# A change to a kernel

A Trainium2 kernel in raw Bass. Each change is traced through the code before it is run; then its result is given, and at the end why.

## The inputs

From the reference program:

~~~python
kernel_name = 'mk_xattn_seq_d4_seqx_r8_5ddc14'
~~~

The reference program's inputs, by name, type and shape:

~~~text
x: float32 [4, 256, 256]
ctx_2048: float32 [4, 256, 256]
mask_BxS2_bf1: bool [4, 256]
mask_BxS2_ik0: int32 [4, 256]
mask_Bx1xSxS2_ff0: float32 [4, 1, 256, 256]
L0_xattn_ln1_scale: float32 [256]
L0_xattn_ln1_offset: float32 [256]
L0_xattn_wq1: float32 [256, 2048]
L0_xattn_bq1: float32 [2048]
L0_xattn_wk1: float32 [256, 2048]
L0_xattn_bk1: float32 [2048]
L0_xattn_wv1: float32 [256, 2048]
L0_xattn_bv1: float32 [2048]
L0_xattn_wo1: float32 [2048, 256]
L0_xattn_bo1: float32 [256]
L0_xattn_bias_k1: float32 [1, 1, 16, 128]
L0_xattn_bias_v1: float32 [1, 1, 16, 128]
L0_xattn_ln2_scale: float32 [256]
L0_xattn_ln2_offset: float32 [256]
L0_xattn_wq2: float32 [256, 2048]
L0_xattn_bq2: float32 [2048]
L0_xattn_wk2: float32 [256, 2048]
L0_xattn_bk2: float32 [2048]
L0_xattn_wv2: float32 [256, 2048]
L0_xattn_bv2: float32 [2048]
L0_xattn_wo2: float32 [2048, 256]
L0_xattn_bo2: float32 [256]
L0_xattn_bias_k2: float32 [1, 1, 16, 128]
L0_xattn_bias_v2: float32 [1, 1, 16, 128]
L0_xattn_ln_mlp_scale: float32 [256]
L0_xattn_ln_mlp_offset: float32 [256]
L0_xattn_w_fc1: float32 [256, 1024]
L0_xattn_b_fc1: float32 [1024]
L0_xattn_w_fc2: float32 [1024, 256]
L0_xattn_b_fc2: float32 [256]
L1_xattn_ln1_w: float32 [256]
L1_xattn_ln1_b: float32 [256]
L1_xattn_q_w: float32 [256, 256]
L1_xattn_q_b: float32 [256]
L1_xattn_k_w: float32 [256, 256]
L1_xattn_k_b: float32 [256]
L1_xattn_v_w: float32 [256, 256]
L1_xattn_v_b: float32 [256]
L1_xattn_cproj_w: float32 [256, 256]
L1_xattn_cproj_b: float32 [256]
L1_xattn_ln2_w: float32 [256]
L1_xattn_ln2_b: float32 [256]
L1_xattn_fc_w: float32 [256, 1024]
L1_xattn_fc_b: float32 [1024]
L1_xattn_proj_w: float32 [1024, 256]
L1_xattn_proj_b: float32 [256]
L2_xattn_q_w: float32 [256, 256]
L2_xattn_q_b: float32 [256]
L2_xattn_kv_w: float32 [256, 512]
L2_xattn_kv_b: float32 [512]
L2_xattn_out_w: float32 [256, 256]
L2_xattn_out_b: float32 [256]
L2_xattn_postnorm_w: float32 [256]
L2_xattn_mlp_w1: float32 [256, 1024]
L2_xattn_mlp_b1: float32 [1024]
L2_xattn_mlp_w2: float32 [1024, 256]
L2_xattn_mlp_b2: float32 [256]
L3_xattn_Wq: float32 [256, 256]
L3_xattn_bq: float32 [256]
L3_xattn_Wk: float32 [256, 64]
L3_xattn_bk: float32 [64]
L3_xattn_Wv: float32 [256, 64]
L3_xattn_bv: float32 [64]
L3_xattn_Wo: float32 [256, 256]
L3_xattn_bo: float32 [256]
L3_xattn_gamma: float32 [256]
L3_xattn_beta: float32 [256]
~~~

## The kernel

This version passes the check below. Parts that the changes do not touch are left out, as marked.

~~~python
import math
from contextlib import ExitStack
import concourse.bass as bass
from concourse import mybir
F32 = mybir.dt.float32
F32R = mybir.dt.float32r
BF16 = mybir.dt.bfloat16
ALU = mybir.AluOpType
ACT = mybir.ActivationFunctionType
AX = mybir.AxisListType
NB = 4
TOK = 256
# ... lines 13 to 30 left out
def f32(ap):
    return ap.bitcast(F32)
# ... lines 33 to 55 left out
NROW = len(ROWS)
# ... lines 57 to 83 left out
def mm3(pe, o, wh, wl, xh, xl, first, last, skip=False):
    pe.matmul(o, wh, xh, start=first, stop=False, skip_group_check=skip)
    pe.matmul(o, wh, xl, start=False, stop=False, skip_group_check=skip)
    return pe.matmul(o, wl, xh, start=False, stop=last, skip_group_check=skip)
def ln_stats(dve, w, S, tag, k, src, scr, rms=False):
# ... lines 89 to 99 left out
def ln_rsqrt(pool, w, S, tag, k, scr, eps, neghalf, rms=False):
# ... lines 101 to 109 left out
def ln_norm(dve, w, S, tag, k, src, scr, rms=False):
# ... lines 111 to 167 left out
        self.S = Sems(nc, top)
# ... lines 169 to 191 left out
    S, r, p = c.S, k % 4, PIECES[k]
# ... lines 193 to 210 left out
    S, w = c.S, c.act_w
# ... lines 212 to 227 left out
    S, w = c.S, c.dve_w
# ... lines 229 to 236 left out
    S, w = c.S, c.pool_w
# ... lines 238 to 265 left out
NORMS = {0: [(2, "stats")], 1: [(2, "norm")], 3: [(2, "turn"), (2, "scale"), (3, "stats")],
         4: [(2, "parts"), (3, "norm")], 5: [(3, "turn"), (3, "scale")], 6: [(3, "parts")]}
def mlp_turn(c, s, b):
    S, w = c.S, c.pe_w
# ... lines 270 to 280 left out
    S, dve, w, m, scr = c.S, c.dve, c.dve_w, s.m, s.scr(c, b)
# ... lines 282 to 301 left out
def mlp_sp(c, s, prev, nxt):
    sp, w, S = c.sp, c.sp_w, c.S
    before_end(c, w, prev)
    sp.dma_start(s.b2[:], c.dram["rows"][s.row]).then_inc(S["ld_b2"], 16)
# ... lines 306 to 314 left out
    S, pe, w, m = c.S, c.pe, c.pe_w, s.m
# ... lines 316 to 333 left out
    S, act, w, m = c.S, c.act, c.act_w, s.m
# ... lines 335 to 342 left out
    S, dve, w, I = c.S, c.dve, c.dve_w, 16 * s.m + i
# ... lines 344 to 346 left out
def mlp_pe(c, s, prev, nxt):
    S, pe, w, m = c.S, c.pe, c.pe_w, s.m
# ... lines 349 to 372 left out
    for i in range(17):
# ... lines 374 to 380 left out
        for b, x in NORMS.get(i, ()):
            if x == "turn":
# ... lines 383 to 390 left out
    S, act, w, m = c.S, c.act, c.act_w, s.m
# ... lines 392 to 407 left out
    S, dve, w, m = c.S, c.dve, c.dve_w, s.m
# ... lines 409 to 435 left out
    S, pool, w, m = c.S, c.pool, c.pool_w, s.m
# ... lines 437 to 466 left out
    S = c.S
# ... lines 468 to 478 left out
AHEAD = {114: [(0, "stats")], 115: [(0, "norm")], 116: [(0, "turn"), (0, "scale")], 118: [(0, "parts")],
         119: [(1, "stats")], 120: [(1, "norm")], 121: [(1, "turn"), (1, "scale")], 127: [(1, "parts")]}
# ... lines 481 to 499 left out
def attn_sp(c, s):
    S, sp, w, dram = c.S, c.sp, c.sp_w, c.dram
# ... lines 502 to 520 left out
    sp.dma_start(s.bo[:], dram["rows"][ROWS["bo0"]]).then_inc(S["ld_bo"], 16)
    for t in range(NI + 4):
# ... lines 523 to 530 left out
        if t == 48:
            w.wait_ge(S["pool_xb"], 4)
            sp.dma_start(s.bo[:], dram["rows"][ROWS["bo1"]]).then_inc(S["ld_bo"], 16)
def attn_pe(c, s, nxt):
    S, pe, w = c.S, c.pe, c.pe_w
# ... lines 536 to 621 left out
    for t in range(NI + 4):
# ... lines 623 to 640 left out
        for b, x in AHEAD.get(t, ()):
            if x == "turn":
# ... lines 643 to 646 left out
    S, act, w = c.S, c.act, c.act_w
# ... lines 648 to 716 left out
def attn_dve(c, s, nxt):
    S, dve, w = c.S, c.dve, c.dve_w
# ... lines 719 to 758 left out
    def values_less(m):
        vb = s.VB[:].rearrange("p (a b) -> p a b", a=2)
        w.wait_ge(S["pe_v"], m + 1)
        w.wait_ge(S["pool_u"], m + 1)
        dve.tensor_tensor(vb, vb, s.U[:, m % 3, 0].unsqueeze(1).broadcast_to([128, 2, 256]), ALU.add
# ... lines 764 to 828 left out
            if k not in ON_POOL:
                piece_dve(c, k)
        if t == NI + 3:
            mlp_low(c, nxt, 0)
        if t >= 4 and (t - 4) % 16 == 15:
            residual((t - 4) // 16)
        if 3 <= t < NI + 3:
            heads_out(t - 3)
        if 2 <= t < NI + 2:
            probs(t - 2)
        if t // 16 < 7:
            n = t // 16 + 1
            if t % 16 == 7:
                stats(n)
            if t % 16 == 8:
                norm(n)
            if t % 16 == 10:
                scaled(n)
            if t % 16 == 11:
                tokens_low(n)
        if t == 62:
            key_biases(1)
        for b, x in AHEAD.get(t, ()):
            mlp_ahead_dve(c, nxt, b, x)
def attn_pool(c, s, nxt):
    S, pool, w = c.S, c.pool, c.pool_w
    def rsqrt(n):
        ln_rsqrt(pool, w, S, "ln", n, s.scr, 1e-5, c.neghalf)
    def out_bias(n):
        b = n % 4
        w.wait_ge(S["ln_xn"], n + 1)
        w.wait_ge(S["ld_bo"], 16 * (n // 4 + 1))
        for t in range(2):
            m = pool.tensor_tensor(c.X[:, 2 * b + t, :], c.X[:, 2 * b + t, :], s.bo[:], ALU.add)
        m.then_inc(S["pool_xb"])
    def key_column(i):
        a, b, h = dec(i)
        w.wait_ge(S["pe_s"], i - 1)
        w.wait_ge(S["dve_bk"], a + 1)
        pool.tensor_copy(s.KT[:, i % 2, :, 256:258], f32(s.BK[:, h])).then_inc(S["pool_kcol"])
    def value_rows(m):
        w.wait_ge(S[f"ld_u{m % 3}"], 16 * (m // 3 + 1))
        pool.tensor_tensor(s.U[:, m % 3, 0], s.U[:, m % 3, 0], s.U[:, m % 3, 1], ALU.subtract).then_inc(S["pool_u"])
    def probs(i):
        r = i % 4
        w.wait_ge(S["dve_rl"], i + 1)
        for t in range(2):
            m = pool.tensor_scalar(s.E[:, i % 3, t, 0:256], s.E[:, i % 3, t, 0:256], s.rl[:, r, t:t + 1], None,
                                   ALU.mult)
        m.then_inc(S["pool_p"])
    rsqrt(0)
    key_column(0)
    value_rows(0)
    out_bias(0)
    for t in range(NI + 4):
        if t + 1 < NI:
            key_column(t + 1)
        for place in range(2):
            for k in pieces_at(t, place):
                if k in ON_POOL:
                    piece_pool(c, k)
        if t < NI:
            probs(t)
        if t % 2 == 0 and t // 2 + 1 < NI // 2:
            value_rows(t // 2 + 1)
        if t // 16 < 7:
            if t % 16 == 7:
                rsqrt(t // 16 + 1)
            if t % 16 == 11:
                out_bias(t // 16 + 1)
        for b, x in AHEAD.get(t, ()):
            if x == "stats":
                mlp_rsqrt(c, nxt, b)
def attn_end(c, w):
    S = c.S
    w.wait_ge(S["pe_w"], NI)
    w.wait_ge(S["act_split"], 92)
    w.wait_ge(S["act_ot"], NI)
    split_done(S, w, 92)
    w.wait_ge(S["dve_x"], 8)
# ... lines 909 to 917 stand in the diff
               "pv": (16, 16, 32), "os": (16, 16, 32), "g": (16, 32, 32)}
IN_MLP = {1: {0: ["mask"], 4: ["maskrow"], 6: ["k0", "k1", "kh", "kl"], 7: ["v0", "v1", "va", "k_out", "mask_out"],
              8: ["stats"], 9: ["norm"], 10: ["turn", "scale"], 11: ["th", "tl", "res"], 12: ["q0", "q1", "qh", "ql"],
              13: ["q_out", "stats+"], 14: ["norm+"]},
          2: {0: ["mask"], 4: ["maskrow"], 6: ["k0", "k1", "kh", "kl"], 7: ["v0", "v1", "va", "k_out", "mask_out"],
              9: ["turn", "th", "tl", "res"], 10: ["q0", "q1", "qh", "ql"], 11: ["q_out", "x0", "x1", "xh", "xl"],
              12: ["x_out", "v2", "v3", "vb"]},
          3: {3: ["mask"], 6: ["k0", "kh", "kl"], 7: ["v0", "v1", "va", "k_out"], 8: ["maskparts"],
              9: ["turn", "th", "tl", "res"], 10: ["q0", "q1", "qh", "ql"], 11: ["q_out"]}}
# ... lines 927 to 945 stand in the diff
              2: {2: [(0, "stats")], 5: [(0, "norm")], 8: [(0, "turn"), (0, "scale")], 11: [(0, "parts")],
                  14: [(1, "stats")], 17: [(1, "norm")], 20: [(1, "turn"), (1, "scale")], 23: [(1, "parts")]}}
PIECES_AT = {1: {}, 2: {1: 96, 4: 97, 7: 98, 10: 99}, 3: {}}
class Heads:
    def __init__(self, c, l, sl, n_x, Y, above):
        self.above = above
        self.l, self.W, self.n_x, self.Y = l, c.W[sl], n_x, Y
        self.nh, self.d, self.nkv = nh, d, nkv = {1: (16, 16, 16), 2: (16, 16, 16), 3: (32, 8, 8)}[l]
        self.nkt = nkt = 4 if l == 2 else 2
        self.NK = 128 * nkt
        self.units = nkt // 2
        self.G, self.L = GROUP[l], LAG[l]
        self.NR, self.NV = RING[l]
        self.P, self.KP = nh // 2, nkv if l == 3 else nkv // 2
        self.N = NB * self.P
        self.WD = WIDTH[l]
        self.TB = 2 * self.P * self.units // self.WD
        self.T = NB * self.TB
        self.four = 4 * self.units // self.WD
        self.R = 3 * d + (0 if l == 3 else 1)
        self.rep, self.rp = nh // nkv, 2 if l == 3 else 1
        self.nm_t = 2 if l != 3 else 1
        self.ch = 16 + {1: 2, 2: 5, 3: 8}[l]
        self.o = {n: sum(k[:l - 1]) for n, k in TILE_COUNTS.items()}
        self.SB, self.STB, self.OB, self.MB, self.RB, self.PB = c.B[1:3], c.B[3:5], c.B[0], c.B[5], c.B[6], c.B[7]
        self.n_po = 2 * (nh // 16)
        self.qh, self.ql, self.kh, self.kl = (c.stage[:, n, :].bitcast(F32R).rearrange("p (a b) -> p a b", a=2)
                                              for n in range(4))
        self.Q, self.K, self.V = {}, {}, {}
    def take_batch(self, j):
        self.main = self.main if self.Q else self.c_tiles()
        sb = self.main
        if j < self.NR:
            self.Q[j] = sb("Q", [128, self.P, 256], F32R)
            self.K[j] = sb("K", [128, self.KP, self.NK], F32R)
        self.V[j] = sb("V", [128, self.nkt, self.nkv, 32])
    def take_first(self, c):
        self.c_tiles = c.tiles
        self.rest = sb = c.tiles()
        self.take_batch(0)
        if self.l == 3:
            self.M3, self.MT = sb("M3", [128, 2, 2, 256]), sb("MT", [128, 2, 2, 256])
            self.MTh, self.MTl = sb("MTh", [128, 2, 512], F32R), sb("MTl", [128, 2, 512], F32R)
        else:
            self.mask = c.dram[f"mask{self.l}"]
            self.mraw = sb("mraw", [128, 2, 256], self.mask.dtype, self.above)
            self.mrow = sb("mrow", [128, 2, self.NK], F32R, self.above)
        if self.l == 2:
            self.xh, self.xl = sb("xh", [128, 2, 256], F32R), sb("xl", [128, 2, 256], F32R)
        self.vb, self.ob = sb("vb", [128, 256], F32, self.above), sb("ob", [128, 256], F32, self.above)
        self.qbs = sb("qbs", [128, 2], F32, self.above)
    def take_rest(self, c):
        for j in range(1, max(self.NR, self.NV)):
            self.take_batch(j)
        sb = self.main
        self.NPT = KEPT[self.l]
        self.PT = [sb("PT", [128, self.nkt, 256]) for _ in range(self.NPT)]
        self.nm = sb("nm", [128, 4, self.G, 2])
        self.np = sb("np", [128, 2, 2, 2, self.G // 2, 2], F32R)
        self.rows = sb("rows", [128, 2, 128], F32R)
        if self.l == 3:
            self.Em = sb("Em", [128, 4, 256], BF16)
        if self.l == 3:
            self.identR = sb("identR", [128, 128], F32R)
        sb = self.rest
        self.OS = sb("OS", [128, 2, self.nh // 4, 256])
        self.On = sb("On", [128, 2, 256])
        self.rl = sb("rl", [128, 2, self.nh], F32, self.above)
        self.OTh, self.OTl = sb("OTh", [128, 2, 256], F32R), sb("OTl", [128, 2, 256], F32R)
        if self.l == 3:
            self.gam, self.bet = sb("gam", [128, 256]), sb("bet", [128, 256])
            self.Yo = sb("Yo", [128, 2, 2, 256])
    def x_bank(self, b):
        return self.MB if b else self.PB
    def all(self, n):
        return TILE_COUNTS[n][self.l - 1]
    def chosen(self, b, steps):
        steps = [(b + (x[-1] == "+") - (x[-1] == "-"), x.rstrip("+-")) for x in steps]
        return [(b, x) for b, x in steps if b < NB]
    def during(self, i):
# ... lines 1026 to 1033 left out
    def posts_at(self, n):
        b, k = divmod(n - self.L - sum(MEET[self.l]) + 1, self.TB)
        if self.l == 3 and b == 3 and k in POSTS_LAST:
            return 3, POSTS_LAST[k]
        return (b - 1, POSTS[self.l].get(k, ())) if 0 < b < NB else (0, ())
# ... lines 1039 to 1056 left out
    def turns_at(self, n):
        g, r = divmod(n - TURN[self.l] + 1, self.G * self.units // self.WD)
# ... lines 1059 to 1067 left out
    S = c.S
# ... lines 1069 to 1093 left out
def prep_bank_free(s, w, S, b, x):
# ... lines 1095 to 1097 left out
        before = order[order.index(x) - 1]
    elif b:
        before, k, b = HELD[l][min(b - 1, 1)][-1], k - 1, b - 1
# ... lines 1101 to 1107 left out
    elif before == "v":
        w.wait_ge(S["v0"], k + 1)
    elif before == "w":
        w.wait_ge(S["v1"], b + 1)
# ... lines 1112 to 1115 left out
def heads_prep_sp(c, s, b, x):
    S, sp, w, dram, l = c.S, c.sp, c.sp_w, c.dram, s.l
# ... lines 1118 to 1123 left out
    def spread(P, rows, dst, n, sem):
        for y in range(2):
            at = slice(64 * y + n, 64 * y + n + 3 * d - 2, 3)
            src = P[64 * y:64 * y + 64] if rows == 128 else P[0:64, 0, :]
            sp.dma_start(f32(dst[at]), f32(src)).then_inc(S[sem], 16)
    if x == "mask" and l == 3:
# ... lines 1130 to 1134 left out
    elif x == "mask":
        if b >= 2:
            w.wait_ge(S["mask_row"], s.pk(b) - 1)
        sp.dma_start(s.mraw[:, j, :], s.mask[b]).then_inc(S[f"ld_mask{j}"], 16)
        if b == 0:
            sp.dma_start(s.vb[:], dram["rows"][ROWS[f"vb{l}"]]).then_inc(S["ld_vb"], 16)
            sp.dma_start(s.ob[:], dram["rows"][ROWS[f"ob{l}"]]).then_inc(S["ld_ob"], 16)
    if x == "mask" and l == 3 and b == 0:
        sp.dma_start(s.vb[:], dram["rows"][ROWS[f"vb{l}"]]).then_inc(S["ld_vb"], 16)
        sp.dma_start(s.ob[:], dram["rows"][ROWS[f"ob{l}"]]).then_inc(S["ld_ob"], 16)
    elif x == "mask_out":
# ... lines 1146 to 1150 left out
    elif x == "q_out":
        slot_free("q")
        w.wait_ge(S["hq"], s.pk(b) + 1)
        spread(s.qh, 128, s.Q[r], 0, "dma_hq")
        spread(s.qh, 128, s.Q[r], 1, "dma_hq")
        w.wait_ge(S["lq"], s.pk(b) + 1)
        spread(s.ql, 128, s.Q[r], 2, "dma_lq")
    elif x == "k_out":
        slot_free("k")
        rows, K = 64 if l == 3 else 128, s.K[r][:, :, 0:256]
        w.wait_ge(S["hk"], s.pk(b) + 1)
        spread(s.kh, rows, K, 0, "dma_hk")
        spread(s.kh, rows, K, 2, "dma_hk")
        w.wait_ge(S["lk"], s.pk(b) + 1)
        spread(s.kl, rows, K, 1, "dma_lk")
    elif x == "x_out":
        slot_free("k")
        K = s.K[r][:, :, 256:512]
        w.wait_ge(S["hx"], b + 1)
        spread(s.xh, 128, K, 0, "dma_hx")
        spread(s.xh, 128, K, 2, "dma_hx")
        w.wait_ge(S["lx"], b + 1)
        spread(s.xl, 128, K, 1, "dma_lx")
def heads_prep_pe(c, s, b, x):
    S, pe, w, l, W, ps = c.S, c.pe, c.pe_w, s.l, s.W, s.PB
# ... lines 1176 to 1195 left out
    if x == "turn":
# ... lines 1197 to 1203 left out
    elif x in ("q0", "q1"):
# ... lines 1205 to 1208 left out
        if x == "q1":
            z.then_inc(S["pq"])
    elif x in ("k0", "k1"):
# ... lines 1212 to 1214 left out
        if x == "k1" or l == 3:
            z.then_inc(S["pk"])
    elif x in ("v0", "v1"):
# ... lines 1218 to 1220 left out
        if x == "v1":
            z.then_inc(S["pe_v0"])
    elif x in ("x0", "x1"):
# ... lines 1224 to 1232 left out
        if x == "x1":
            z.then_inc(S["px"])
    elif x in ("v2", "v3"):
# ... lines 1236 to 1238 left out
        if x == "v3":
            z.then_inc(S["pe_v1"])
def heads_prep_act(c, s, b, x):
    S, act, w, l = c.S, c.act, c.act_w, s.l
    hTh = c.hTh[:, :, 0:256]
    def high(name, idx, bias, P, rows, n, ps=s.PB):
# ... lines 1245 to 1247 left out
        for m in range(n):
            z = act.activation(P[0:rows, m, :], ps[0:rows, m * 256:m * 256 + 256], ACT.Identity, bias=bias(m))
# ... lines 1250 to 1258 left out
    if x == "th" and l == 1:
# ... lines 1260 to 1262 left out
    elif x == "th":
# ... lines 1264 to 1266 left out
    elif x == "qh":
        w.wait_ge(S["qbs"], l)
        high("q", s.pk(b), lambda m: s.qbs[:, m:m + 1], s.qh, 128, 2)
    elif x == "kh":
        rows = 64 if l == 3 else 128
        high("k", s.pk(b), lambda m: c.col("kb", l, m)[0:rows], s.kh, rows, s.nm_t)
    elif x == "xh":
        high("x", b, lambda m: c.col("kb", l, m), s.xh, 128, 2, s.x_bank(b))
def heads_prep_dve(c, s, b, x):
    S, dve, w, l, d, nh = c.S, c.dve, c.dve_w, s.l, s.d, s.nh
    j, Xb, hTh, hTl = b % 2, c.X[:, 2 * b:2 * b + 2, :], c.hTh[:, :, 0:256], c.hTl[:, :, 0:256]
    def low(name, idx, bias, H, L, rows, n, ps=s.PB):
        w.wait_ge(S["h" + name], idx + 1)
        w.wait_ge(S["dma_l" + name], 32 * idx)
        for m in range(n):
            z = dve.scalar_tensor_tensor(out=L[0:rows, m, :], in0=ps[0:rows, m * 256:m * 256 + 256], scalar=bias(m),
                                         in1=f32(H[0:rows, m, :]), op0=ALU.add, op1=ALU.subtract)
        z.then_inc(S["l" + name])
    def values(half):
# ... lines 1286 to 1290 left out
        for t in range(2):
            z = dve.tensor_tensor(s.V[r][:, 2 * half + t, :, 0:d],
                                  s.PB[:, t * 256:t * 256 + wd].rearrange("p (h d) -> p h d", d=d),
                                  s.vb[:, 0:wd].rearrange("p (h d) -> p h d", d=d), ALU.add)
# ... lines 1295 to 1315 left out
    elif x == "tl":
# ... lines 1317 to 1319 left out
    elif x == "ql":
        low("q", s.pk(b), lambda m: s.qbs[:, m:m + 1], s.qh, s.ql, 128, 2)
    elif x == "kl":
        rows = 64 if l == 3 else 128
        if b == 0:
            dve.tensor_scalar(s.qbs[:], c.col("qb", l, 0, 2), QSCALE[s.ch], None, ALU.mult).then_inc(S["qbs"])
        low("k", s.pk(b), lambda m: c.col("kb", l, m)[0:rows], s.kh, s.kl, rows, s.nm_t)
    elif x == "xl":
        low("x", b, lambda m: c.col("kb", l, m), s.xh, s.xl, 128, 2, s.x_bank(b))
    elif x == "va":
        w.wait_ge(S["pe_v0"], s.pk(b) + 1)
        values(0)
    elif x == "vb":
        w.wait_ge(S["pe_v1"], b + 1)
        values(1)
def heads_prep_pool(c, s, b, x):
    S, pool, w, l, j = c.S, c.pool, c.pool_w, s.l, b % 2
    if x == "maskrow":
# ... lines 1338 to 1347 left out
    elif x == "res":
# ... lines 1349 to 1356 left out
def heads_post_pe(c, s, b, x):
    S, pe, w, l, W = c.S, c.pe, c.pe_w, s.l, s.W
# ... lines 1359 to 1372 left out
    elif x == "onT":
        w.wait_ge(S["h_on"], s.po(b + 1, 0))
        turn4(pe, s.MB, s.On, c.ident).then_inc(S["h_onT"])
    elif x in ("c0", "c1"):
# ... lines 1377 to 1385 left out
def heads_post_act(c, s, b, x):
    S, w = c.S, c.act_w
    if x == "oth":
# ... lines 1389 to 1391 left out
def heads_post_dve(c, s, b, x):
    S, dve, w, d, nh = c.S, c.dve, c.dve_w, s.d, s.nh
    if x[:2] == "on" and x != "onT":
# ... lines 1395 to 1404 left out
    elif x == "otl":
# ... lines 1406 to 1414 left out
    elif x == "fstats":
# ... lines 1416 to 1418 left out
    elif x == "fnorm":
        ln_norm(dve, w, S, "ln", 24 + b, s.Y[:, 2 * b:2 * b + 2, :], c.scr)
def heads_post_pool(c, s, b, x):
    S, pool, w = c.S, c.pool, c.pool_w
    if x == "fstats":
        ln_rsqrt(pool, w, S, "ln", 24 + b, c.scr, 1e-6, c.neghalf)
    elif x == "fnorm":
# ... lines 1426 to 1435 left out
def close_pe(c, s):
    S, pe, w, W, P = c.S, c.pe, c.pe_w, s.W, s.pk(3)
# ... lines 1438 to 1448 left out
    w.wait_ge(S["v0"], P + 1)
# ... lines 1450 to 1458 left out
        for e in range(2):
            o, k = 512 + e * 256, slice(t * 128, t * 128 + 128)
            z = mm3(pe, s.SB[t][:, 0:256], s.OTh[:, e, k], s.OTl[:, e, k], W[:, o:o + 256], W[:, CH + o:CH + o + 256],
                    e == 0, e == 1)
        z.then_inc(S["h_c"])
def close_act(c, s):
    S, w, P = c.S, c.act_w, s.pk(3)
    w.wait_ge(S["h_c"], P)
    for t in range(2):
        k = slice(t * 128, t * 128 + 128)
        w.wait_ge(S["h_onT"], P + 1 + t)
        c.act.copy(s.OTh[:, :, k], (s.PB, s.RB)[t][:, 0:256].rearrange("p (a b) -> p a b", a=2)).then_inc(S["h_oth"])
def close_dve(c, s):
    S, dve, w, d, P = c.S, c.dve, c.dve_w, s.d, s.pk(3)
    scr = c.scr
    st, mv, rs = scr["st"], scr["mv"], scr["rs"]
    def divided(t):
        v = (s.MB, s.RB)[t][:].rearrange("p (h c) -> p h c", c=32)
        rl = s.rl[:, t, 16:32]
        w.wait_ge(S["h_po"], s.po(3, 2 + t) + 1)
        dve.reciprocal(rl, v[:, :, d]).then_inc(S["h_rl"])
        w.wait_ge(S["h_rl"], s.po(3, 2 + t) + 1)
        dve.tensor_tensor(s.On[:, t, 16 * d:32 * d].rearrange("p (h d) -> p h d", d=d), v[:, :, 0:d],
                          rl.unsqueeze(2).broadcast_to([128, 16, d]), ALU.mult).then_inc(S["h_on"])
    def low(t):
        k = slice(t * 128, t * 128 + 128)
        w.wait_ge(S["h_oth"], P + 1 + t)
        dve.tensor_tensor(s.OTl[:, :, k], (s.PB, s.RB)[t][:, 0:256].rearrange("p (a b) -> p a b", a=2),
                          f32(s.OTh[:, :, k]), ALU.subtract).then_inc(S["h_otl"])
    def moments(t):
        X = s.Y[:, 6 + t, :]
        w.wait_ge(S["h_c"], P + 1 + t)
        w.wait_ge(S["h_xb"], P + 1)
        dve.tensor_tensor(X, s.SB[t][:, 0:256], X, ALU.add).then_inc(S["h_y"])
        w.wait_ge(S["h_y"], P + 1 + t)
        dve.bn_stats(st[:, t, :], X).then_inc(S["ln_stats"])
        w.wait_ge(S["ln_stats"], 28 + t)
        dve.bn_aggr(mv[:, t, :], st[:, t, :]).then_inc(S["ln_moments"])
        w.wait_ge(S["ln_moments"], 28 + t)
    def centred(t):
        w.wait_ge(S["ld_gam"], 16)
        w.wait_ge(S["st_out1"], 16)
        dve.scalar_tensor_tensor(out=s.Yo[:, 1, t, :], in0=s.Y[:, 6 + t, :], scalar=mv[:, t, 0:1], in1=s.gam[:],
                                 op0=ALU.subtract, op1=ALU.mult).then_inc(S["f_centred"])
    def scaled(t):
        w.wait_ge(S["f_centred"], t + 1)
        w.wait_ge(S["ln_rsqrt"], 28 + t)
        w.wait_ge(S["ld_bet"], 16)
        dve.scalar_tensor_tensor(out=s.Yo[:, 1, t, :], in0=s.Yo[:, 1, t, :], scalar=rs[:, 4 + t:5 + t], in1=s.bet[:],
                                 op0=ALU.mult, op1=ALU.add).then_inc(S["f_out"])
    w.wait_ge(S["h_onT"], P)
    for t in range(2):
        divided(t)
    w.wait_ge(S["h_c"], P)
    for t in range(2):
        low(t)
    moments(0)
    centred(0)
    moments(1)
    scaled(0)
    centred(1)
    scaled(1)
def close_pool(c, s):
    S, pool, w = c.S, c.pool, c.pool_w
    mv, rs = c.scr["mv"], c.scr["rs"]
    for t in range(2):
        w.wait_ge(S["ln_moments"], 28 + t)
        pool.tensor_scalar(rs[:, 2 + t:3 + t], mv[:, t, 1:2], 1e-6, None, ALU.add).then_inc(S["ln_eps"])
        w.wait_ge(S["ln_eps"], 28 + t)
        pool.tensor_tensor(rs[:, 4 + t:5 + t], rs[:, 2 + t:3 + t], c.neghalf[:, 0:1], ALU.pow).then_inc(S["ln_rsqrt"])
def close_sp(c, s):
    S, sp, w = c.S, c.sp, c.sp_w
    for t in range(2):
        w.wait_ge(S["f_out"], 4 + t)
        sp.dma_start(c.dram["out"][3][128 * t:128 * t + 128], s.Yo[:, 1, t, :]).then_inc(S["st_out1"], 16)
def heads_sp(c, s):
    S, sp, w, dram, l = c.S, c.sp, c.sp_w, c.dram, s.l
    def maxima_rows(g):
        b, pair, n = g * s.G // s.nh, g * s.G % s.nh // 2, s.G // 2
        w.wait_ge(S["t_rows"], s.o["g"] + g + 1)
# ... lines 1539 to 1545 stand in the diff
        sp.dma_start(s.bet[:], dram["rows"][ROWS["beta"]]).then_inc(S["ld_bet"], 16)
    for n in range(s.steps() + 1):
        for g in s.turns_at(n):
            maxima_rows(g)
        for b, x in s.preps(n - 1):
            heads_prep_sp(c, s, b, x)
        if l == 2 and n == 3 * s.TB + 1:
            spread_done(c, w, 2)
            for k in PIECES_AT[2].values():
                piece_sp(c, k)
        b, steps = s.posts_at(n - 2)
        if "fnorm" in steps:
            w.wait_ge(S["f_out"], b + 1)
            sp.dma_start(dram["out"][b].rearrange("(t p) d -> p t d", p=128), s.Yo[:, b % 2]
                         ).then_inc(S[f"st_out{b % 2}"], 16)
    if l == 3:
        close_sp(c, s)
        w.wait_ge(S["st_out0"], 32)
        w.wait_ge(S["st_out1"], 48)
def heads_pe(c, s, nxt):
    S, pe, w, l = c.S, c.pe, c.pe_w, s.l
    nh, nkt = s.nh, s.nkt
    def ready(b):
        for x in "qk":
            w.wait_ge(S["dma_h" + x], 64 * (s.pk(b) + 1))
            w.wait_ge(S["dma_l" + x], 32 * (s.pk(b) + 1))
        if l == 2:
            w.wait_ge(S["dma_hx"], 64 * (b + 1))
            w.wait_ge(S["dma_lx"], 32 * (b + 1))
        if l != 3:
            w.wait_ge(S[f"dma_mask{b % 2}"], 32 * (2 * (l - 1) + b // 2 + 1))
    def by_query(n):
        p, u, y = s.unit(n)
        q, r = p % s.P, p // s.P % s.NR
        at = slice(64 * y, 64 * y + s.R)
        w.wait_ge(S["t_mx"], s.o["mx"] + (n - 1) * (2 if l == 3 else 1))
        if l == 2:
            pe.matmul(s.SB[y][:], s.Q[r][at, q, u * 128:u * 128 + 128], s.K[r][at, q, :], start=True, stop=True
                      ).then_inc(S["t_s"])
            return
        for e in range(2):
            z = pe.matmul(s.SB[y][:, 256 * e:256 * e + 256], s.Q[r][at, q, 128 * e:128 * e + 128],
                          s.K[r][at, q // s.rp, :], start=True, stop=True)
        z.then_inc(S["t_s"])
    def by_key(n, e):
        p, u, y = s.unit(n)
        q, r, g = p % s.P, p // s.P % s.NR, 2 * p // s.G
        at, o = slice(64 * y, 64 * y + s.R + 2), (2 * u + e) * 128
        w.wait_ge(S[f"dma_rows{g % 2}"], 32 * ((s.o["g"] + g) // 2 + 1))
        w.wait_ge(S["t_ex"], s.o["ex"] + n - 1)
        if n < 2:
            w.wait_ge(S["m_x"], 4 * (l - 1) + 2)
        z = pe.matmul(s.STB[y][:, 256 * e:256 * e + 256], s.K[r][at, q // s.rp, o:o + 128], s.Q[r][at, q, :],
                      start=l != 3 or e == 0, stop=l != 3, skip_group_check=l == 3)
        if l != 3 and e == 1:
            z.then_inc(S["t_st"])
    def add_mask(n):
        b, bank = n // (s.WD * s.TB), s.STB[n % 2]
        w.wait_ge(S["mask_low"], b + 1)
        w.wait_ge(S["ident_r"], 1)
        pe.matmul(bank[:], s.identR[:], s.MTh[:, b % 2, :], start=False, stop=False, skip_group_check=True)
        pe.matmul(bank[:], s.identR[:], s.MTl[:, b % 2, :], start=False, stop=True, skip_group_check=True
                  ).then_inc(S["t_st"])
    def queries(n, y):
        if y == 0 and n < s.T and n % s.TB == 0:
            ready(n // s.TB)
        if y == 0 and n < 2:
            w.wait_ge(S["m_gelu"], 16 * l)
        for k in s.in_step(n)[y:y + 1]:
            by_query(k)
    def keys(n):
        if l == 3:
            for e in range(2):
                for k in s.in_step(n):
                    by_key(k, e)
            for k in s.in_step(n):
                add_mask(k)
        else:
            for k in s.in_step(n):
                by_key(k, 0)
                by_key(k, 1)
    def attend(gi, k):
        b, g = gi // (nh // 4), gi % (nh // 4)
        i0 = 4 * gi
        w.wait_ge(S["v0"], s.pk(b) + 1)
        if l == 2:
            w.wait_ge(S["v1"], b + 1)
# ... lines 1633 to 1664 left out
    for n in range(s.steps()):
# ... lines 1666 to 1682 left out
        for b, x in s.norms(n):
            if x == "turn":
                if b == 0:
                    w.wait_ge(S["v0"] if l == 1 else S["v1"], 4)
# ... lines 1687 to 1689 left out
def heads_act(c, s, nxt):
    S, act, w, l = c.S, c.act, c.act_w, s.l
# ... lines 1692 to 1704 left out
    def maxima_rows(g):
# ... lines 1706 to 1708 left out
        act.copy(s.rows[0:4 * s.G, g % 2, :], s.RB[0:4 * s.G, 0:128]).then_inc(S["t_rows"])
# ... lines 1710 to 1748 left out
    S, dve, w, l = c.S, c.dve, c.dve_w, s.l
# ... lines 1750 to 1787 left out
    S, pool, w, l = c.S, c.pool, c.pool_w, s.l
# ... lines 1789 to 1812 left out
def program(nc, x_in, ctx_in, mask1, mask2, mask3, mask3t, wts, cols_in, rows_in, vrows, ident_in, out):
    dram = {"x": x_in, "ctx": ctx_in, "mask1": mask1, "mask2": mask2, "mask3": mask3, "mask3t": mask3t, "wts": wts,
            "cols": cols_in, "rows": rows_in, "vrows": vrows, "ident": ident_in, "out": out}
    with ExitStack() as top:
        c = Common(nc, top, dram)
        S, sb = c.S, c.tiles()
# ... lines 1819 to 1884 left out
def layouts(i):
    import numpy as np
    A = {n: np.asarray(v) for n, v in i.items()}
# ... lines 1888 to 1942 left out
    rows = np.stack([A["L0_xattn_bo1"], A["L0_xattn_bo2"], A["L0_xattn_b_fc2"], A["L1_xattn_v_b"],
                     A["L1_xattn_cproj_b"], A["L1_xattn_proj_b"], kvb[1::2], A["L2_xattn_out_b"],
                     A["L2_xattn_mlp_b2"], vb3, A["L3_xattn_bo"], A["L3_xattn_gamma"], A["L3_xattn_beta"]])
    rows = np.ascontiguousarray(np.broadcast_to(rows[:, None, :], (NROW, 128, 256)))
# ... lines 1947 to 1951 left out
    return {"x": np.ascontiguousarray(A["x"]), "ctx": ctx,
            "mask1": m1,
            "mask2": m2, "mask3": m3, "mask3t": m3t,
            "wts": wts, "cols": cols, "rows": rows, "vrows": vrows, "ident": np.eye(128, dtype=np.float32)}
# ... lines 1956 to 1968 left out
~~~

## The check

Each version is built for the chip and then run in the instruction-level simulator with its race detector on. The run must end, and the outputs must be finite and agree with the reference within bounds. A version can fail by a data race, a semaphore race, a deadlock, NaN or inf, wrong values, a read of memory that it has not written, or a refusal by the build. The simulator fills memory that was never written with NaN and refuses most reads of bytes that still belong to an earlier tile.

## Change 1, to the kernel above

~~~diff
--- before.py
+++ after.py
@@ -909,9 +909,9 @@
     w.wait_ge(S["pool_p"], NI)
 RING = {1: (3, 3), 2: (2, 2), 3: (2, 2)}
 WIDTH = {1: 1, 2: 1, 3: 2}
-LAG = {1: 13, 2: 15, 3: 5}
+LAG = {1: 11, 2: 11, 3: 4}
 GROUP = {1: 4, 2: 2, 3: 4}
-TURN = {1: 3, 2: 4, 3: 1}
+TURN = {1: 3, 2: 3, 3: 1}
 MEET = {1: (2, 2), 2: (2, 4), 3: (1, 1)}
 KEPT = {1: 8, 2: 7, 3: 6}
 TILE_COUNTS = {"s": (64, 128, 128), "mx": (64, 128, 256), "st": (64, 128, 128), "ex": (64, 128, 128),
@@ -927,19 +927,19 @@
 IN_LAYER = {1: {0: ["mask", "turn", "scale"], 1: ["th", "res"], 2: ["tl", "k0"], 3: ["k1", "kh", "maskrow"],
                 4: ["kl", "k_out"], 5: ["q0", "mask_out"], 6: ["q1", "qh"], 7: ["ql", "q_out"], 9: ["v0"],
                 10: ["v1", "va"], 12: ["stats+"], 14: ["norm+"]},
-            2: {0: ["mask", "turn", "th"], 1: ["tl"], 2: ["res"], 4: ["q0"], 5: ["q1", "qh"], 6: ["ql", "maskrow"],
-                12: ["k0"], 13: ["k1", "kh"], 14: ["kl", "x0"], 15: ["x1", "xh"],
-                16: ["xl", "mask_out", "q_out", "k_out"], 17: ["x_out"], 20: ["v0"], 21: ["v1", "va"], 28: ["v2"],
-                29: ["v3", "vb"]},
+            2: {0: ["mask", "v2-"], 1: ["v3-", "vb-"], 4: ["turn", "th"], 5: ["tl"], 6: ["res"], 8: ["q0"],
+                9: ["q1", "qh"], 10: ["ql", "maskrow"], 16: ["k0"], 17: ["k1", "kh"], 18: ["kl", "x0"],
+                19: ["x1", "xh"], 20: ["xl", "mask_out", "q_out", "k_out"], 21: ["x_out"], 24: ["v0"],
+                25: ["v1", "va"]},
             3: {0: ["mask", "turn", "th", "tl", "res"], 2: ["q0"], 3: ["q1", "qh", "ql"], 5: ["k0", "kh", "kl"],
                 6: ["q_out", "k_out"], 8: ["v0", "v1", "va"], 10: ["maskparts"]}}
 ON_PE = {"turn", "q0", "q1", "k0", "k1", "x0", "x1", "v0", "v1", "v2", "v3"}
 HELD = {1: ("kvtq", "tkqv"), 2: ("kvtqxw", "tqkvw"), 3: ("kvtq", "tqkv")}
-POSTS = {1: {0: ["po0", "on0"], 1: ["po1", "on1"], 2: ["onT", "oth"], 3: ["otl"], 4: ["c0"], 5: ["c1", "y"]},
-         2: {2: ["po0", "on0"], 3: ["po1", "on1"], 5: ["onT", "oth"], 6: ["otl"], 18: ["c0"], 19: ["c1", "y"]},
-         3: {0: ["po0", "on0"], 1: ["po1", "on1"], 2: ["po2", "on2"], 3: ["po3", "on3"], 4: ["onT", "oth", "otl"],
-             6: ["c0", "c1", "y"], 7: ["fstats"], 8: ["fnorm"]}}
-POSTS_LAST = {9: ["po0", "on0"], 10: ["po1", "on1"]}
+POSTS = {1: {2: ["po0", "on0"], 3: ["po1", "on1"], 4: ["onT", "oth"], 5: ["otl"], 6: ["c0"], 7: ["c1", "y"]},
+         2: {10: ["po0", "on0"], 11: ["po1", "on1"], 13: ["onT", "oth"], 14: ["otl"], 18: ["c0"], 19: ["c1", "y"]},
+         3: {1: ["po0", "on0"], 2: ["po1", "on1"], 3: ["po2", "on2"], 4: ["po3", "on3"], 5: ["onT", "oth", "otl"],
+             7: ["c0", "c1", "y"], 8: ["fstats"], 9: ["fnorm"]}}
+POSTS_LAST = {10: ["po0", "on0"], 11: ["po1", "on1"]}
 POSTS_MLP = [["po0", "on0"], ["po1", "on1"], ["onT", "oth", "otl"], ["c0", "c1", "y"]]
 NEXT_NORMS = {1: {0: [(0, "stats")], 2: [(0, "norm")], 4: [(0, "turn"), (0, "scale")], 6: [(0, "parts")],
                   8: [(1, "stats")], 10: [(1, "norm")], 12: [(1, "turn"), (1, "scale")], 14: [(1, "parts")]},
@@ -1539,7 +1539,8 @@
         for y in range(2):
             at = 64 * y + s.R
             sp.dma_start(f32(s.Q[b % s.NR][at:at + 2, pair:pair + n, :]),
-                           f32(s.rows[4 * n * y:4 * n * y + 4 * n, g % 2, :])).then_inc(S[f"dma_rows{g % 2}"], 16)
+                         f32(s.rows[4 * n * y:4 * n * y + 4 * n, g % 2, :])
+                         ).then_inc(S[f"dma_rows{g % 2}"], 16)
     mlp_end(c, w, l - 1)
     if l == 3:
         sp.dma_start(s.gam[:], dram["rows"][ROWS["gamma"]]).then_inc(S["ld_gam"], 16)
~~~

### Trace

1. The hunks in order.
- `LAG` goes from (13, 15, 5) to (11, 11, 4): `s.L`, read in `posts_at` and in lines left out.
- `TURN[2]` goes from 4 to 3: `turns_at`, `maxima_rows`, bank `RB`, `s.rows`, `t_rows`, `dma_rows0/1`.
- `IN_LAYER[2]` moves four steps later, except `mask`; `v2`, `v3`, `vb` become `v2-` at 0 and `v3-`, `vb-` at 1: banks `PB` and `x_bank`, `s.V`, `hTh/hTl`, `pe_v1`, `v1`.
- `POSTS` and `POSTS_LAST` keys rise: `MB`, `OS`, `On`, `OTh/OTl`, `h_po`, `h_on`, `h_c`.
- The `dma_start` in `maxima_rows` is only re-wrapped: same operands, `dma_rows{g % 2}`, 16.

2. Sizes. Layer 1: P = 8, units = 1, WD = 1, TB = 16. Layer 2: P = 8, units = 2, WD = 1, TB = 32, T = 128. Layer 3: P = 16, WD = 2, TB = 16. No tile shape changes, so there is no space sum.

3. Step numbers of the posts. `posts_at` computes `divmod(n - self.L - sum(MEET[self.l]) + 1, self.TB)`, so n = b·TB + k + L + sum(MEET) − 1.
- Layer 1: before k + 16 with k = 0..5, after k + 14 with k = 2..7. Both give 16..21.
- Layer 3: before k + 6, after k + 5 with every key one higher, `POSTS_LAST` included (9 + 6 = 10 + 5 = 15). Same steps.
- Layer 2: before k + 20, giving po0 22, po1 23, onT 25, otl 26, c0 38, c1 39. After k + 16, giving 26, 27, 29, 30, 34, 35.

All keys stay below TB. The posts of layers 1 and 3 keep their places against the preparation.

4. Layer 2, posts against preparation. Modulo 32 the old positions were po 22, 23, onT 25, otl 26, c 6, 7, with preparation at q0 4, x0 14, v0 20, v2 28, v3 29. The new positions are po 26, 27, onT 29, otl 30, c 2, 3, with turn 4, q0 8, x0 18, v0 24, v2 32, v3 33.

Everything up to `otl` and all the preparation except `mask` move by the same +4, so their mutual order holds. Among the posts the exception is c0/c1. They used to fall after the next turn and q1. Now they fall at 34, 35, after `v3-` (33) and before the next turn (36).

Does c then precede its inputs? `otl` at 30 comes earlier in program order. The bank and waits of c0/c1 are in lines 1377 to 1385, left out.

5. The suffix `-`. Does the builder know it? `chosen` has `b + (x[-1] == "+") - (x[-1] == "-")` and `x.rstrip("+-")`, so the name becomes `v2`, which is in `ON_PE`.

The filter is `if b < NB` with no lower bound. Can b reach −1? `IN_MLP[2]` prepares batch 0 whole, down to `12: ["x_out", "v2", "v3", "vb"]`, so in-layer preparation in period j serves batch j + 1.

With j = 0, the base batch is 1 and `v2-` gives batch 0, not −1. That raises the sharper question of step 6.

6. Is batch 0's second value half made twice? If `preps` passed the period-0 `-` steps on, the following would happen.
- `z.then_inc(S["pe_v1"])` would fire five times.
- For b = 1, `w.wait_ge(S["pe_v1"], b + 1)` = 2 would be met by the repeated batch 0, and `values(1)` would read `s.PB` before batch 1's v3.
- The repeat would also rewrite `s.V[0]`.

Batch 3 also needs its `v2-` at period 3 (n = 96, 97). The base batch is then 4; `chosen` maps it to 3 and keeps it, while it drops `mask` for batch 4.

The passing tables hold no `-` entry, yet `chosen` decodes it after the shift and before the filter. How `preps` treats period 0 is in lines 1026 to 1033, left out, so the printed lines show no repeat.

7. Are the values of batch b ready before they are used? `attend` has `w.wait_ge(S["v1"], b + 1)` on PE. PE must therefore issue v2 and v3 of batch b before that wait, or it blocks itself.
- Batch 1: v2 and v3 at about n = 32, 33.
- Keys lag by L = 11, so batch 1's first key step is near n = 43 and its first `attend` later.
- Batch 3: 97 against about 107.

The producer is ahead by ten steps, so no cycle forms there.

8. Ring slots in layer 2, `RING` (2, 2). Batch 2's `q_out`/`k_out` overwrite `s.Q[0]`, `s.K[0]` in period 1, after `slot_free`.
- Batch 0's last key unit 31 runs near 31 + L: 46 before, 42 now.
- `q_out` stood at 32 + 16 = 48 and now stands at 52. The gap widens from 2 to 10.
- `va` into `s.V[0]`: 53 before, 57 now. Batch 0's last `attend` ends near 32 + L + 6: 53 before, 49 now. This gap widens too.

On the consumer side, `x_out` of batch 1 at step 21 precedes `ready(1)` at n = 32, which waits `dma_hx` ≥ 128 and `dma_lx` ≥ 64. The counts per batch are unchanged.

9. Bank chain. `HELD[2][1]` = "tqkvw" is unchanged. The new issue order per batch is turn, q, k, x, v, then w in the next period at 0 and 1, then the next turn at 4. The chain order is preserved.

For that turn, `prep_bank_free` takes `before` = "w" with `b - 1` and waits `w.wait_ge(S["v1"], b + 1)`. The matching `vb` is issued on DVE at step 1, ahead of step 4, so `PB` is free by semaphore. Whether v2/v3 read `hTh`, which `th` overwrites at step 4, is left out; they come before it in any case.

10. Maxima rows against the shorter lag. `by_key` waits `dma_rows{g % 2}` ≥ `32 * ((s.o["g"] + g) // 2 + 1)` on PE, and the turn for g is also PE work. From `divmod(n - TURN + 1, G * units // WD)`, the turn for group g falls near n = (g + 1)·4 + TURN − 1.
- Layer 2, g = 0: turn at 6, first key at 11. Before it was 7 against 15.
- Layer 1: 6 against 11.
- Layer 3: period 2, turn near 2 against 4.

In each layer the turn is still issued first. The layer 3 margin is the thinnest, about two steps; the exact condition on r is left out. In layer 2 the last query of group 0 is unit 3, which precedes the turn at 6. The SP DMA itself is held by `w.wait_ge(S["t_rows"], s.o["g"] + g + 1)`.

11. Posts against `attend`. Since L drops while post steps stay or rise, po0 now comes k = 2, 10 and 1 steps after the batch closes, against 0, 2 and 0 before. Can the next batch overrun `OS`? Its shape is `[128, 2, nh // 4, 256]`, two batch slots. The reuse comes a full period later (16, 32, 16 steps), beyond the latest po key (3, 11, 4). The last batch's `POSTS_LAST` key 11 lands at n = 48 + 16 = 64 as before. Whether `steps()` still covers it depends on unseen lines using L; it needs k ≤ 16 relative to the same offset.

12. Weighing. No printed line produces a fault that is certain on every schedule. The open risks, in rank, are a repeated batch-0 value step through unseen `preps` (step 6), the thin layer 3 turn-to-key margin (step 10), and the moved c0/c1 (step 4). The riskiest new access is the late write of `s.V` by `vb-`, read in `attend`, which `w.wait_ge(S["v1"], b + 1)` orders. The forecast is a pass.

Verdict before the run: it passes the check (chance of passing: 72 in 100).

### Result

The version passed the check.

## Why change 1 passed

A near version deadlocked:

~~~text
DeadlockException: Deadlock detected!
simulate(): machine quiescent with 1 timeline(s) still parked — deadlock:
  Core 0: SP is stuck at I-18797 (DMACopy, kernel.py:1533): s_f_out (Sem233) is 4 and must be >= 5. Everything found on this core that adds to it has run; DVE I-21902 (TensorScalarPtr, kernel.py:1507) is the last in program order.
~~~

From that version to this one:

~~~diff
--- before.py
+++ after.py
@@ -940,5 +940,5 @@
          3: {1: ["po0", "on0"], 2: ["po1", "on1"], 3: ["po2", "on2"], 4: ["po3", "on3"], 5: ["onT", "oth", "otl"],
              7: ["c0", "c1", "y"], 8: ["fstats"], 9: ["fnorm"]}}
-POSTS_LAST = {9: ["po0", "on0"], 10: ["po1", "on1"]}
+POSTS_LAST = {10: ["po0", "on0"], 11: ["po1", "on1"]}
 POSTS_MLP = [["po0", "on0"], ["po1", "on1"], ["onT", "oth", "otl"], ["c0", "c1", "y"]]
 NEXT_NORMS = {1: {0: [(0, "stats")], 2: [(0, "norm")], 4: [(0, "turn"), (0, "scale")], 6: [(0, "parts")],
~~~

The change holds because each post of layer 3 keeps its step. `posts_at` computes `divmod(n - self.L - sum(MEET[self.l]) + 1, self.TB)`, so n = 16·b + k + L + 1. `LAG[3]` drops from 5 to 4, so each key must rise by one. The weakest place is `POSTS_LAST`, whose branch `if self.l == 3 and b == 3 and k in POSTS_LAST` is taken first and hides the same key of `POSTS[3]`.

The near version kept keys 9 and 10 while `POSTS[3]` had moved `fnorm` to 9. At b = 3, k = 9 (n = 62) it returns `po0`, `on0` of batch 3, and `fnorm` of batch 2 is never issued. `close_sp` waits `S["f_out"]` at `4 + t`, which counts on three earlier increments, one per `fnorm` (the wait is `b + 1`; the incrementing line is left out), plus two from `scaled`. With one missing the count ends at 2 + 2 = 4, as the message says: "is 4 and must be >= 5", with the DVE `scaled` the last adder.

In the original, `fnorm` sat at key 8, clear of 9 and 10. Here keys 10 and 11 clear keys 1 to 9. The rule comes from the code; the count comes from the message.

On a chip. No chip run of this version is shown, and a pass in the simulator leaves that open.

The trace in hindsight. Two clauses about c0/c1 of layer 2 are false, and neither bears on the result. Step 1 says the `POSTS` keys rise, but keys 18 and 19 of `POSTS[2]` are unchanged. Step 11 says post steps stay or rise, but c0/c1 fall from 38, 39 to 34, 35, as step 3 itself counts. Step 3 decided it: the recount "9 + 6 = 10 + 5 = 15" shows `POSTS_LAST` moving with `POSTS[3]`. It did not name what that shift prevents, the early return hiding `fnorm` of batch 2 and leaving `f_out` one short, and step 12 chose `vb-` as the riskiest place instead. Steps 4, 6, 10 and 11 rested on left-out lines (c0/c1, `preps`, the condition in `turns_at`, `steps()`); the `attend` steps 53 and 49 in step 8 were estimates. The pass settles, for the simulator run only, that a repeated batch-0 value step, the layer 3 turn margin and the moved c0/c1 caused no fault.

To carry over. When schedule tables share one step index and one of them overrides another by an early return, as `POSTS_LAST` does over `POSTS[3]`, check after any shift of keys that the two key sets stay disjoint. Then count the increments behind each fixed wait such as `4 + t`.
